# A change to a kernel

A Trainium2 kernel in Tile. Each change is traced through the code before it is run; then its result is given, and at the end why.

## The inputs

From the reference program:

~~~python
kernel_name = 'mk_gnn_resnorm_d1_gnn_128_8f17db'
def setup_inputs(seed: int = 0):
    np.random.seed(seed)
    _w = jnp.asarray
    def _rec_inputs():
        import jax
        import jax.numpy as jnp
        _gk = jax.random.key(seed)
        x = -0.0008691 + 1 * jax.random.normal(jax.random.fold_in(_gk, 1), (50000, 128), jnp.float32)
        _s = jax.random.randint(jax.random.fold_in(_gk, 2), (800000,), 0, 50000, jnp.int32)
        _d = jax.random.randint(jax.random.fold_in(_gk, 3), (800000,), 0, 50000, jnp.int32)
        _loop = jnp.arange(50000, dtype=jnp.int32)
        src = jnp.concatenate([_s, _d, _loop])
        dst = jnp.concatenate([_d, _s, _loop])
        _o = jnp.argsort(dst, stable=True)
        src = src[_o]
        dst = dst[_o]
        edge_type_2 = jax.random.randint(jax.random.fold_in(_gk, 12), (1650000,), 0, 2, jnp.int32)
        return x, src, dst, edge_type_2
    x, src, dst, edge_type_2 = _rec_inputs()
    def _L0_gnn_setup():
        import jax, jax.numpy as jnp
        import numpy as np
        IN_DIM = 128
        OUT_DIM = 128
        N_NODES = 10000
        N_EDGES = 640000
        key = jax.random.key(seed)
        ks = jax.random.split(key, 9)
        X = jax.random.normal(ks[0], (N_NODES, IN_DIM), dtype=jnp.float32)
        edge_index = jax.random.randint(ks[1], (2, N_EDGES), 0, N_NODES, dtype=jnp.int64)
        edge_types = jax.random.randint(ks[2], (N_EDGES,), 0, 2, dtype=jnp.int64)
        s = 1.0 / np.sqrt(IN_DIM)
        W_data = jax.random.uniform(ks[3], (OUT_DIM, IN_DIM), minval=-s, maxval=s, dtype=jnp.float32)
        b_data = jax.random.uniform(ks[4], (OUT_DIM,), minval=-s, maxval=s, dtype=jnp.float32)
        W_control = jax.random.uniform(ks[5], (OUT_DIM, IN_DIM), minval=-s, maxval=s, dtype=jnp.float32)
        b_control = jax.random.uniform(ks[6], (OUT_DIM,), minval=-s, maxval=s, dtype=jnp.float32)
        W_self = jax.random.uniform(ks[7], (OUT_DIM, IN_DIM), minval=-s, maxval=s, dtype=jnp.float32)
        b_self = jax.random.uniform(ks[8], (OUT_DIM,), minval=-s, maxval=s, dtype=jnp.float32)
        return {'X': X, 'edge_index': edge_index, 'edge_types': edge_types, 'W_data': W_data, 'b_data': b_data, 'W_control': W_control, 'b_control': b_control, 'W_self': W_self, 'b_self': b_self}
    _L0_gnn_all = _L0_gnn_setup()
    _L0_gnn_in = {k: v for k, v in _L0_gnn_all.items() if k in ('W_data', 'b_data', 'W_control', 'b_control', 'W_self', 'b_self', )}
    del _L0_gnn_all
    return {
        "x": x,
        "src": src,
        "dst": dst,
        "edge_type_2": edge_type_2,
        "L0_gnn_W_data": _L0_gnn_in["W_data"],
        "L0_gnn_b_data": _L0_gnn_in["b_data"],
        "L0_gnn_W_control": _L0_gnn_in["W_control"],
        "L0_gnn_b_control": _L0_gnn_in["b_control"],
        "L0_gnn_W_self": _L0_gnn_in["W_self"],
        "L0_gnn_b_self": _L0_gnn_in["b_self"],
    }
~~~

## The kernel

This version passes the check below. Parts that the changes do not touch are left out, as marked.

~~~python
import numpy as np
from contextlib import ExitStack
import concourse.bacc as bacc
import concourse.bass as bass
import concourse.tile as tile
from concourse import mybir
from concourse._compat import with_exitstack
from concourse.bass_utils import run_bass_kernel_spmd
from concourse.masks import make_identity
F32 = mybir.dt.float32
BF16 = mybir.dt.bfloat16
U8 = mybir.dt.uint8
I32 = mybir.dt.int32
AF = mybir.ActivationFunctionType
ALU = mybir.AluOpType
AX = mybir.AxisListType
SP = mybir.EngineType.SP
ACT = mybir.EngineType.Activation
DVE = mybir.EngineType.DVE
N = 50000
D = 128
ROW = 4 * D
E = 1650000
P = 128
EPS = 1e-5
CH = 128
DST_PAD = 65536
R = 14
W = 64
Q = 2
PASS = 7
B = 124
C = R * Q
F = 53
LATE = 10
FX = LATE + F
R1 = R + 1
H = R + 1
C1 = Q * R1
SIZES = [P] * R
SIZE = sum(SIZES)
CE = Q * SIZE
S = 80
LOAD = 28
BE = CE + Q * (F + S)
NBLK = 2 + (E + LATE - CE) // BE
REST = E + LATE - CE - (NBLK - 2) * BE
REST_ROWS = [min(n, max(0, REST - q * SIZE - sum(SIZES[:r]))) for q in range(Q) for r, n in enumerate(SIZES)]
RCH = sum(n > 0 for n in REST_ROWS)
assert len(SIZES) == R and sum(REST_ROWS) == REST
GB = 10
GROUPS = -(-NBLK // GB)
GC = GB * C1
AHEAD = 2
SLOTS = 5
FAR = 4
ALONE = 2 * (FAR + 1)
RAHEAD = 5
LOOP = 2048.0
COLS = 256
LANE = 32
STACK = 2 * LANE + GB
U = 35
CPP = -(-(-(-E // CH) + U) // P)
NCH = CPP * P
EPAD = NCH * CH
BIG = 16384.0
NB = 125
BLOCKS = N // NB
G = 8
BGROUPS = BLOCKS // G
QB = -(-BLOCKS // P)
assert NB * BLOCKS == N and G * BGROUPS == BLOCKS and (QB * P) % G == 0 and NCH < BIG
TBL = GROUPS * GB
GS = GB * Q
PAD = 16
SPAN = 8
WIDE = SPAN * B
WG = -(-NBLK // SPAN)
CLAMPED = "it was clamped to this"
def plain(b):
    return b == 0 or b >= NBLK - 1
def row_bcast(ap, n=P):
    return bass.AP(tensor=ap.tensor, offset=ap.offset, ap=[[0, n], *ap.ap])
def straight(ctx, tc, c, x, x_t, edges_t, edges_f, edges_1, dst_first, first_p, out):
    nc = tc.nc
    keep = ctx.enter_context(tc.tile_pool(name="keep", bufs=1))
    keep_ps = ctx.enter_context(tc.tile_pool(name="keep_ps", bufs=1, space=bass.MemoryType.PSUM))
    eds = ctx.enter_context(tc.tile_pool(name="eds", bufs=2))
    ohp = ctx.enter_context(tc.tile_pool(name="ohp", bufs=AHEAD + 1))
    gat = ctx.enter_context(tc.tile_pool(name="gat", bufs=SLOTS))
    one = ctx.enter_context(tc.tile_pool(name="one", bufs=ALONE))
    fil = ctx.enter_context(tc.tile_pool(name="fil", bufs=2))
    stp = ctx.enter_context(tc.tile_pool(name="stp", bufs=3))
    ps = ctx.enter_context(tc.tile_pool(name="ps", bufs=2, space=bass.MemoryType.PSUM))
    ps_r = ctx.enter_context(tc.tile_pool(name="ps_r", bufs=1, space=bass.MemoryType.PSUM))
    ps_l = ctx.enter_context(tc.tile_pool(name="ps_l", bufs=1, space=bass.MemoryType.PSUM))
    ps_o = ctx.enter_context(tc.tile_pool(name="ps_o", bufs=1, space=bass.MemoryType.PSUM))
    ctx.enter_context(tc.manual_schedule())
    idx0 = keep.tile([P, C1], I32, name="idx0")
    nc.sync.dma_start(idx0, edges_t[:, :C1])
    num = keep.tile([P, 2 * W], F32, name="num")
    nc.gpsimd.iota(num, pattern=[[1, 2 * W]], base=0, channel_multiplier=0,
                   allow_small_or_imprecise_dtypes=True)
    FILL = Q * FX + C1
    small = keep_ps.tile([P, 2 * W + FX + 2 * FILL + 2], F32, name="small")
    num_ps, rank_no_ps = small[:, :2 * W], small[:, 2 * W:2 * W + FX]
    lists = [small[:, 2 * W + FX + i * FILL:][:, :FILL] for i in range(2)]
    sums_at = [small[:Q * FX, 2 * W + FX + 2 * FILL + i:][:, :1] for i in range(2)]
    ones_b = keep.tile([P, P], BF16, name="ones_b")
    nc.vector.memset(ones_b, 1.0)
    below = keep.tile([P, P], BF16, name="below")
    nc.gpsimd.affine_select(out=below, in_=ones_b, pattern=[[1, P]], compare_op=ALU.is_gt, fill=0.0,
                            base=0, channel_multiplier=-1)
    nc.vector.tensor_copy(num_ps, num)
    rank_no = keep.tile([P, FX], F32, name="rank_no")
    nc.vector.tensor_scalar(rank_no, num[:, :FX], -LOOP - LATE, None, op0=ALU.add)
    nc.vector.tensor_copy(rank_no_ps, rank_no)
    node_no = keep.tile([Q * FX, 2 * P], F32, name="node_no")
    nc.gpsimd.iota(node_no, pattern=[[1, 2 * P]], base=1, channel_multiplier=0,
                   allow_small_or_imprecise_dtypes=True)
    to_row = keep.tile([P, 2, P], BF16, name="to_row")
    nc.vector.memset(to_row, 0.0)
    for t in range(2):
        nc.vector.memset(to_row[:, t, t:t + 1], 1.0)
    bias = keep.tile([3, D], F32, name="bias")
    for i, b in enumerate((c["b_data"], c["b_ctrl"], c["b_self"])):
        nc.scalar.dma_start(bias[i:i + 1, :], row_bcast(b, 1))
    own_w = keep.tile([P, 2 * D], F32, name="own_w")
    nc.vector.tensor_copy(own_w[:, :D], c["wselfT"])
    nc.vector.tensor_copy(own_w[:, D:], c["ident"])
    ones_f = keep.tile([P, 1], F32, name="ones_f")
    nc.vector.memset(ones_f, 1.0)
    runs = keep.tile([P, 4, PAD + GS + 1], F32, name="runs")
    nc.vector.memset(runs, 0.0)
    fills_f = keep.tile([P, 1], F32, name="fills_f")
    nc.vector.memset(fills_f, float(F))
    last_f = keep.tile([P, 1], F32, name="last_f")
    nc.vector.memset(last_f, float(COLS - 1))
    row_of = keep.tile([STACK, GB], BF16, name="row_of")
    nc.vector.memset(row_of, 0.0)
    for m in range(3):
        nc.vector.tensor_scalar(row_of[m * LANE:m * LANE + GB, :], c["ident"][:GB, :GB], float(COLS ** m), None, op0=ALU.mult)
    loads = {}
    col_g, rk_g, stay_g, cb_g, vp_g, late_g = {}, {}, {}, {}, {}, {}
    stats = keep.tile([P, 2, 2, GROUPS], F32, name="stats")
    nc.vector.memset(stats, 0.0)
    most = keep.tile([P, GROUPS], F32, name="most")
    one_g, off_g = {}, {}
    def offsets(g):
        off = eds.tile([GB * Q, S], I32, name="off")
        nc.vector.tensor_scalar(off, one_g.pop(g), float(ROW), float((N - 1) * ROW), op0=ALU.mult, op1=ALU.min)
        off_g[g] = off
    def load_edges(g):
        t = eds.tile([P, 3, GB, C1], I32, name="sdt", bufs=1)
        nc.sync.dma_start(t.rearrange("p m b c -> p (m b c)"), edges_t[:, g * 3 * GC:(g + 1) * 3 * GC])
        f = eds.tile([GB, 3, Q * FX], I32, name="sdt_f", bufs=1)
        nc.sync.dma_start(f.rearrange("b m f -> b (m f)"), edges_f[g * GB:(g + 1) * GB, :])
        one = eds.tile([GB * Q, S], I32, name="sd1", bufs=1)
        nc.sync.dma_start(one, edges_1[g * GB * Q:(g + 1) * GB * Q, :])
        one_g[g] = one
        loads[g] = {n: t[:, m] for m, n in enumerate("sdt")} | {n + "f": f[:, m] for m, n in enumerate("sdt")}
    load_edges(0)
    BL = TBL
    first_i = keep.tile([P, BL, Q], I32, name="first_i")
    nc.sync.dma_start(first_i.rearrange("p b q -> p (b q)"), row_bcast(dst_first))
    base = keep.tile([P, BL, 1], F32, name="base")
    nc.vector.tensor_scalar(base, first_i[:, :, 0:1], 0.0, float(N - B), op0=ALU.max, op1=ALU.min)
    nc.vector.memset(base[:, 0:1, :], 0.0)
    nc.vector.memset(base[:, NBLK - 1:, :], float(N - B))
    before = keep.tile([P, BL, 1], F32, name="before")
    nc.vector.tensor_scalar(before, base, -1.0, None, op0=ALU.add)
    begin = keep.tile([P, BL, Q], F32, name="begin")
    nc.vector.tensor_tensor(begin, first_i, base.to_broadcast([P, BL, Q]), op=ALU.subtract)
    nc.vector.tensor_scalar(begin, begin, 0.0, float(B - W), op0=ALU.max, op1=ALU.min)
    two_p = keep.tile([GB, 2, Q * GROUPS], I32, name="two_p")
    nc.sync.dma_start(two_p, first_p.rearrange("b (m g) -> b m g", m=2))
    base_p = keep.tile([GB, Q * GROUPS], F32, name="base_p")
    nc.vector.tensor_scalar(base_p, two_p[:, 1, :], 0.0, float(N - B), op0=ALU.max, op1=ALU.min)
    begin_p = keep.tile([GB, Q * GROUPS], F32, name="begin_p")
    nc.vector.tensor_tensor(begin_p, two_p[:, 0, :], base_p, op=ALU.subtract)
    nc.vector.tensor_scalar(begin_p, begin_p, 0.0, float(B - W), op0=ALU.max, op1=ALU.min)
    nc.vector.tensor_tensor(begin_p, begin_p, base_p, op=ALU.add)
    nc.vector.tensor_tensor(begin, begin, base.to_broadcast([P, BL, Q]), op=ALU.add)
    wide = keep.tile([1, WG, SPAN], F32, name="wide")
    bases_f = keep.tile([1, WG * SPAN], F32, name="bases_f")
    first_of_span = bases_f.rearrange("o (w s) -> o w s", s=SPAN)
    within = keep.tile([1, WG, SPAN], F32, name="within")
    at_i = keep.tile([1, WG * SPAN, 4], I32, name="at_i")
    base_i = keep.tile([1, WG, 2 * SPAN], I32, name="base_i")
    shift = keep.tile([1, NBLK], F32, name="shift")
    def block_numbers():
        nc.vector.memset(bases_f, float(N - B))
        nc.vector.tensor_copy(bases_f[:, :NBLK], base[0:1, :NBLK, 0])
        nc.vector.tensor_scalar(wide, first_of_span[:, :, 0:1].to_broadcast([1, WG, SPAN]), float(N - WIDE), None, op0=ALU.min)
# ... lines 196 to 204 left out
    RING = 3
    sums = [keep.tile([P, 3, 2 * B], F32, name=f"sums{i}") for i in range(RING)]
    def clear_sums():
        for t in sums:
            nc.vector.memset(t, 0.0)
            nc.vector.memset(t[0:3, 2, :], 1.0)
            nc.vector.memset(t[0:2, 2, :], 0.0)
    def columns_of(d, t, first, name):
        nz = eds.tile(list(d.shape), F32, name="nz" + name, bufs=1)
        one = ones_f[:d.shape[0], :, None] if len(d.shape) == 3 else ones_f[:d.shape[0], :]
        nc.vector.scalar_tensor_tensor(nz, t, 0.0, one.to_broadcast(list(d.shape)), op0=ALU.not_equal, op1=ALU.mult)
        rel = eds.tile(list(d.shape), F32, name="rel" + name, bufs=1)
        for r, a, f in first(rel, d):
            nc.vector.tensor_tensor(r, a, f, op=ALU.subtract)
        col = eds.tile(list(d.shape), F32, name="col" + name, bufs=1 if name else 2)
        nc.vector.scalar_tensor_tensor(col, nz, float(W), rel, op0=ALU.mult, op1=ALU.add)
        return col, rel, nz
    def check(d, rel, at, name):
        chk = eds.tile(list(d.shape), F32, name="chk" + name, bufs=1)
        nc.vector.scalar_tensor_tensor(chk, d, float(DST_PAD), rel, op0=ALU.is_lt, op1=ALU.mult)
        axes = AX.XY if len(d.shape) == 3 else AX.X
        nc.vector.tensor_reduce(at[0], chk, axes, ALU.min)
        nc.vector.tensor_reduce(at[1], chk, axes, ALU.max)
    def packed(src, col):
        lim = eds.tile(list(col.shape), F32, name="lim", bufs=1)
        nc.vector.scalar_tensor_tensor(lim, col, 0.0, last_f[:, :, None].to_broadcast(list(col.shape)),
                                       op0=ALU.max, op1=ALU.min)
        v = eds.tile(list(col.shape), F32, name="v")
        nc.vector.scalar_tensor_tensor(v, src, float(COLS), lim, op0=ALU.mult, op1=ALU.add)
        return v
    def columns(g):
        for _ in column_steps(g):
            pass
    def column_steps(g):
# ... lines 239 to 242 left out
        def first_of(rel, d):
            yield (rel.rearrange(steps, r=R1), d.rearrange(steps, r=R1),
                   first[:, :, :, None].to_broadcast([P, GB, Q, R1]))
        def first_of_f(rel, d):
            each = "b (q f) -> b q f"
            yield (rel.rearrange(each, f=FX), d.rearrange(each, f=FX),
                   begin_p.rearrange("b (q g) -> b q g", q=Q)[:, :, g:g + 1].to_broadcast([GB, Q, FX]))
        h = eds.tile([P, GB, Q, H], BF16, name="h_loop", bufs=1)
# ... lines 251 to 256 left out
        rank = ps_r.tile([P, GB * Q, H], F32, name="rank")
# ... lines 258 to 262 left out
        col_f, rel_f, _ = columns_of(a["df"], a["tf"], first_of_f, "_f")
        check(a["df"], rel_f, [stats[:GB, 1, m, g:g + 1] for m in range(2)], "_f")
        v = packed(a["s"], col)
        v_f = eds.tile([STACK, Q * FX], BF16, name="v_f")
        nc.vector.memset(v_f, 0.0)
        hi = eds.tile([GB, Q * FX], I32, name="hi", bufs=1)
        nc.vector.tensor_single_scalar(hi, a["sf"], COLS.bit_length() - 1, op=ALU.logical_shift_right)
        low = eds.tile([GB, Q * FX], F32, name="low", bufs=1)
# ... lines 271 to 277 left out
        cb = eds.tile([P, GB, C1], F32, name="cb")
        nc.vector.scalar_tensor_tensor(cb, nz, float(P), a["d"], op0=ALU.mult, op1=ALU.add)
        nc.vector.tensor_tensor(cb, cb, before[:, g * GB:(g + 1) * GB, :].to_broadcast([P, GB, C1]), op=ALU.subtract)
        rk = eds.tile([P, GB, C1], F32, name="rk")
        of_step = rk.rearrange("p b (q r) -> p (b q) r", r=R1)
        nc.vector.scalar_tensor_tensor(of_step, hs_[:, :, :R1], -LOOP, rank[:, :, :R1], op0=ALU.mult, op1=ALU.add)
        at = Q if g == 0 else 0
        n = (min((g + 1) * GB, NBLK - 1) - g * GB) * Q
        up, low = runs[:, :2], runs[:, 2:]
        nc.vector.scalar_tensor_tensor(up[:, 0, PAD + 1:], rank[:, :, R], -1.0, fills_f.to_broadcast([P, GS]),
                                       op0=ALU.mult, op1=ALU.add)
        if g == 0:
            nc.vector.memset(up[:, 0, PAD:PAD + 1 + at], 0.0)
        else:
            nc.vector.tensor_tensor(up[:, 0, PAD:PAD + 1], late_g[g - 1][:, GS:], late_g[g - 1][:, GS:], op=ALU.max)
        by, i = 1, 0
        while by <= GS:
            nc.vector.tensor_tensor(up[:, 1 - i, PAD:], up[:, i, PAD:], up[:, i, PAD - by:PAD + GS + 1 - by], op=ALU.add)
            by, i = 2 * by, 1 - i
        total = up[:, i, PAD:]
        yield
        least, by, i = up[:, i, :], 1, 0
        while by <= GS:
            nc.vector.tensor_tensor(low[:, i, PAD:], least[:, PAD:], least[:, PAD - by:PAD + GS + 1 - by], op=ALU.min)
            least, by, i = low[:, i, :], 2 * by, 1 - i
        late = eds.tile([P, GS + 1], F32, name="late")
        nc.vector.tensor_tensor(late, total, least[:, PAD:], op=ALU.subtract)
        late_g[g] = late
        if n > at:
            nc.vector.tensor_reduce(most[:, g:g + 1], late[:, at + 1:n + 1], AX.X, ALU.max)
        else:
            nc.vector.memset(most[:, g:g + 1], 0.0)
        nc.vector.tensor_tensor(of_step, of_step, late[:, :GS, None].to_broadcast([P, GS, R1]), op=ALU.subtract)
        stay = eds.tile([P, GB, C1], F32, name="stay")
        nc.vector.scalar_tensor_tensor(stay, rk, F - LOOP, v, op0=ALU.is_ge, op1=ALU.mult)
        col_g[g], rk_g[g], stay_g[g], cb_g[g], vp_g[g] = col, rk, stay, cb, v_f
        if g == GROUPS - 1:
            idxs[NBLK - 1] = a["s"][:, NBLK - 1 - g * GB, :]
    def spread(b):
        if plain(b):
            return
        g, i = divmod(b, GB)
        vf = lists[b % 2][:, :Q * FX]
        nc.tensor.matmul(vf, row_of[:, i:i + 1].to_broadcast([STACK, P]), vp_g[g], start=True, stop=True)
    def fill(b):
        if plain(b):
            return
        g, i = divmod(b, GB)
        two = lists[b % 2]
        vf, cb = two[:, :Q * FX], two[:, Q * FX:]
        nc.vector.tensor_copy(cb, cb_g[g][:, i, :])
        m = fil.tile([P, C1, FX], F32, name="m", bufs=1)
        nc.vector.tensor_tensor(m, rk_g[g][:, i, :, None].to_broadcast([P, C1, FX]),
                                rank_no_ps[:, None, :].to_broadcast([P, C1, FX]), op=ALU.is_equal)
        new = fil.tile([P, C1, FX], F32, name="new", bufs=1)
        nc.vector.tensor_tensor(new.rearrange("p (q r) f -> p q r f", r=R1), m.rearrange("p (q r) f -> p q r f", r=R1),
                                vf.rearrange("p (q f) -> p q f", f=FX)[:, :, None, :].to_broadcast([P, Q, R1, FX]),
                                op=ALU.mult)
        v = fil.tile([P, C1], F32, name="v_new")
        nc.vector.tensor_reduce(v, new, AX.X, ALU.add)
        vi = fil.tile([P, C1], I32, name="vi")
        nc.vector.tensor_tensor(vi, v, stay_g[g][:, i, :], op=ALU.add)
        idx = fil.tile([P, C1], I32, name="idx", bufs=RAHEAD + 2)
        nc.vector.tensor_single_scalar(idx, vi, COLS.bit_length() - 1, op=ALU.logical_shift_right)
        nc.vector.scalar_tensor_tensor(col_g[g][:, i, :], idx, -float(COLS), vi, op0=ALU.mult, op1=ALU.add)
        idxs[b] = idx
        old = fil.tile([P, C1, FX], F32, name="new", bufs=1)
        nc.vector.tensor_tensor(old, m, cb[:, :, None].to_broadcast([P, C1, FX]), op=ALU.mult)
        by = fil.tile([P, Q, FX], BF16, name="by")
        with nc.allow_low_precision(reason="whole numbers below 256, one of them not 0"):
            nc.vector.tensor_reduce(by, old.rearrange("p (q r) f -> p q f r", r=R1), AX.X, ALU.add)
        bys[b] = by
    def left_out_columns(b):
        if not plain(b):
            pc = sums_at[b % 2]
            nc.tensor.matmul(pc, bys.pop(b).rearrange("p q f -> p (q f)"), ones_b[:, 0:1], start=True, stop=True)
            pcs[b] = pc
    def left_out_matrix(b):
        if not plain(b):
            z = fil.tile([Q * FX, 2, P], BF16, name="z", bufs=RAHEAD + 1)
            at = fil.tile([Q * FX, 1], F32, name="at")
            nc.vector.tensor_copy(at, pcs.pop(b))
            nc.vector.tensor_scalar(z.rearrange("p t n -> p (t n)"), node_no, at, None, op0=ALU.is_equal)
            zs[b] = z
    def left_out_numbers(b):
        if not plain(b):
            z = zs.pop(b)
            pl = ps_l.tile([P, 3, P], F32, name="pl")
            nc.tensor.matmul(pl[:, :2, :].rearrange("p t n -> p (t n)"), ones_b[:Q * FX, :],
                             z.rearrange("p t n -> p (t n)"), start=True, stop=True)
            for t in range(2):
                nc.tensor.matmul(pl[:, 2, :], to_row[:Q * FX, t, :], z[:, t, :], start=t == 0, stop=t == 1)
            pls[b] = pl
    def left_out_rows(b):
        if not plain(b):
            rows = pls[b][:, :2, :B]
            nc.vector.tensor_tensor(rows, rows, xTs[b][:, None, :].to_broadcast([P, 2, B]), op=ALU.mult)
    def chunks_of(b, q):
        n = RCH if b == NBLK - 1 else C if b < NBLK else 0
        return range(q * R, max(q * R, min((q + 1) * R, n)))
    def column(k):
        return k // R * R1 + k % R
    def steps_of(b):
        return [q for q in range(Q) if len(chunks_of(b, q))]
    def passes_of(b):
        of = 2 if b == NBLK - 1 else PASS
        for p in range(C // of):
            q = p * of // R
            yield q, [k for k in chunks_of(b, q) if k // of == p]
    idxs = {0: idx0}
    bys, pcs, zs, pls, bases = {}, {}, {}, {}, {}
    ys, ohs, cnts, accs, xTs, pos, hs, mvs, sds, os_ = {}, {}, {}, {}, {}, {}, {}, {}, {}, {}
    x_t_bytes = x_t.bitcast(U8)
    out_bytes = out.rearrange("n d -> (n d)").bitcast(U8)
    wides, places = {}, {}
    def window(b):
        if b % SPAN:
            return
        n = min(SPAN, NBLK - b)
        w = b // SPAN
        _, regs = nc.values_load_multi_w_load_instructions(
            base_i[0:1, w, :1 + n], engines=[SP], min_val=0, max_val=(N - B) * ROW,
            skip_runtime_bounds_check_because=CLAMPED)
        for i in range(n):
            bases[b + i] = regs[1 + i]
        at = nc.s_assert_within(regs[0], 0, (N - WIDE) * 4, skip_runtime_bounds_check_because=CLAMPED)
        xw = stp.tile([P, WIDE], F32, name="xw")
        nc.sync.dma_start(xw.bitcast(U8), x_t_bytes[:, bass.ds(at, 4 * WIDE)])
        wides[w] = xw
    def positions(b):
        _, regs = nc.values_load_multi_w_load_instructions(
            at_i[0:1, b, :], engines=[DVE], min_val=0, max_val=WIDE - B, skip_runtime_bounds_check_because=CLAMPED)
        tops = [B - W] * Q + [B, WIDE - B]
        places[b] = [nc.s_assert_within(r, 0, top, skip_runtime_bounds_check_because=CLAMPED)
                     for r, top in zip(regs, tops)]
        xT = stp.tile([P, B], F32, name="xT", bufs=5)
        nc.vector.tensor_copy(xT, wides[b // SPAN][:, bass.ds(places[b][3], B)])
        xTs[b] = xT
    def onehot(b):
        g, i = divmod(b, GB)
        oh = ohp.tile([P, C1, 2 * W], F32, name="oh")
        nc.vector.tensor_tensor(oh, col_g[g][:, i, :, None].to_broadcast([P, C1, 2 * W]),
                                num_ps[:, None, :].to_broadcast([P, C1, 2 * W]), op=ALU.is_equal)
        ohs[b] = oh
    def counts(b):
        cnt = ohp.tile([P, Q, 2 * W], BF16, name="cnt")
        with nc.allow_low_precision(reason="whole numbers up to R1"):
            nc.vector.tensor_reduce(cnt, ohs[b].rearrange("p (q r) w -> p q w r", r=R1), AX.X, ALU.add)
        cnts[b] = cnt
    landed = [tc.alloc_semaphore(f"landed{i}") for i in range(SLOTS)]
    seen = [0] * SLOTS
    pass_no = [0]
    x_rows = x.bitcast(U8)
    def gathers(b, ks):
        i = pass_no[0] % SLOTS
        pass_no[0] += 1
        y = gat.tile([P, R, D], F32, name="y")
        for k in ks:
            r = REST_ROWS[k] if b == NBLK - 1 else SIZES[k % R]
            copy = nc.gpsimd.indirect_dma_start(
                out=y[:r, k % R, :].bitcast(U8), out_offset=None, in_=x_rows,
                in_offset=bass.IndirectOffsetOnAxis(ap=idxs[b][:r, column(k):column(k) + 1], axis=0))
            copy.then_inc(landed[i], 16)
            tc.no_tile_sem_insts.add(copy.ins.name)
            tc.add_to_no_dep_group(f"rows{b}_{ks[0]}", copy.ins)
        seen[i] += 16 * len(ks)
        wait = nc.tensor.wait_ge(landed[i], seen[i])
        tc.declare_fence(wait.ins, group=f"rows{b}_{ks[0]}")
        return y
    x_bytes = x.rearrange("n d -> (n d)").bitcast(U8)
    alone = [tc.alloc_semaphore(f"alone{i}") for i in range(ALONE)]
    got = [0] * ALONE
    alone_no = [0]
    singles = {}
    def single_rows(b):
        if plain(b):
            return
        g, i = divmod(b, GB)
        for q in range(Q):
            j = alone_no[0] % ALONE
            alone_no[0] += 1
            y = one.tile([S, D], F32, name="y1")
            for s0 in range(0, S, LOAD):
                n = min(LOAD, S - s0)
                at = i * Q + q
                _, regs = nc.values_load_multi_w_load_instructions(
                    off_g[g][at:at + 1, s0:s0 + n], engines=[ACT if q else SP], min_val=0, max_val=(N - 1) * ROW,
                    skip_runtime_bounds_check_because=CLAMPED)
                for k, r in enumerate(regs):
                    r = nc.s_assert_within(r, 0, (N - 1) * ROW, skip_runtime_bounds_check_because=CLAMPED)
                    copy = (nc.scalar if q else nc.sync).dma_start(y[s0 + k:s0 + k + 1, :].bitcast(U8),
                                               x_bytes[bass.ds(r, ROW)].rearrange("(p e) -> p e", e=ROW))
                    copy.then_inc(alone[j], 16)
                    tc.no_tile_sem_insts.add(copy.ins.name)
                    tc.add_to_no_dep_group(f"single{b}_{q}", copy.ins)
            got[j] += 16 * S
            singles[b, q] = y, alone[j], got[j]
    def products(b, q, ks):
        of_step = chunks_of(b, q)
        if b == NBLK - 1:
            ys[b, q] = gathers(b, ks)
        elif ks[0] == of_step[0]:
            ys[b, q] = gathers(b, of_step)
        y = ys[b, q]
        if ks[0] == 0:
            accs[b] = ps.tile([P, Q, 3, W], F32, name="acc")
        acc = accs[b][:, q]
        for k in ks:
            r = REST_ROWS[k] if b == NBLK - 1 else SIZES[k % R]
            nc.tensor.matmul(acc[:, :2, :].rearrange("p t w -> p (t w)"), y[:r, k % R, :], ohs[b][:r, column(k), :],
                             start=k == of_step[0], stop=k == of_step[-1] and plain(b))
        if ks[-1] == of_step[-1] and not plain(b):
            y, landed_1, n = singles.pop((b, q))
            wait = nc.tensor.wait_ge(landed_1, n)
            tc.declare_fence(wait.ins, group=f"single{b}_{q}")
            nc.tensor.matmul(acc[:, :2, :].rearrange("p t w -> p (t w)"), y, ohs[b][:S, q * R1 + R, :], start=False, stop=True)
        if ks[-1] == of_step[-1] and q == steps_of(b)[-1]:
            for t in range(2):
                nc.tensor.matmul(accs[b][:, :q + 1, 2, :], to_row[:, t, :], cnts[b][:, :q + 1, t * W:(t + 1) * W],
                                 start=t == 0, stop=t == 1)
    def add(b, q):
        part = sums[b % RING][:, :, bass.ds(places[b][q], W)]
        nc.vector.tensor_tensor(part, accs[b][:, q], part, op=ALU.add)
    def add_all(b):
        for q in steps_of(b):
            add(b, q)
        accs.pop(b)
    def begin_sums(b):
        part = sums[b % RING][:, :, :B]
        if b == 0:
            return
        old = sums[(b - 1) % RING][:, :, bass.ds(places[b][2], B)]
        if plain(b):
            nc.vector.tensor_copy(part, old)
        else:
            nc.vector.tensor_tensor(part, pls.pop(b)[:, :, :B], old, op=ALU.add)
    def own_part(b):
        both = ps_o.tile([B, 2, D], F32, name="po")
        nc.tensor.matmul(both.rearrange("b t d -> b (t d)"), xTs.pop(b), own_w, start=True, stop=False)
        pos[b] = both
    def layer(b):
        if b not in pos:
            own_part(b)
        a = sums[b % RING]
        po = pos[b][:, 0, :]
        nc.tensor.matmul(po, a[0:3, 2, :B], bias, start=False, stop=False)
        for t in range(2):
            nc.tensor.matmul(po, a[:, t, :B], c["wmsgT"][:, t * D:(t + 1) * D], start=False, stop=t == 1)
    def moments(b):
        h = stp.tile([B, D], F32, name="h", bufs=4)
        po = pos.pop(b)
        nc.vector.tensor_copy(h, po[:, 1, :])
        nc.vector.scalar_tensor_tensor(h, po[:, 0, :], 0.0, h, op0=ALU.max, op1=ALU.add)
        st = stp.tile([B, 6], F32, name="st")
        nc.vector.bn_stats(st, h)
        bs = together(b)
        if b == bs[0]:
            mvs[b] = stp.tile([B, 2, 2], F32, name="mv")
        mv = mvs[bs[0]][:, b - bs[0], :]
        nc.vector.bn_aggr(mv, st)
        hs[b] = h
    def together(b):
        return range(b, b + 1) if b == NBLK - 1 else range(b // 2 * 2, min(b // 2 * 2 + 2, NBLK - 1))
    def pair(b):
        return together(b) if b == together(b)[-1] else ()
    def root(bs):
        sd = stp.tile([B, 2], F32, name="sd")
        nc.scalar.activation(sd[:, :len(bs)], mvs[bs[0]][:, :len(bs), 1], AF.Sqrt, bias=c["eps"][:B, :])
        sds[bs[0]] = sd
    def store(bs):
        mv = mvs.pop(bs[0])
        rstd = stp.tile([B, 2], F32, name="rstd")
        nc.vector.reciprocal(rstd[:, :len(bs)], sds.pop(bs[0])[:, :len(bs)])
        for i, b in enumerate(bs):
            o = stp.tile([B, D], F32, name="o", bufs=8)
            nc.vector.tensor_scalar(o, hs.pop(b), mv[:, i, 0:1], rstd[:, i:i + 1], op0=ALU.subtract, op1=ALU.mult)
            os_[b] = o
    def store_rows(b):
        rows = out_bytes[bass.ds(bases.pop(b), B * ROW)].rearrange("(p e) -> p e", e=ROW)
        nc.sync.dma_start(rows, os_.pop(b).bitcast(U8))
    def find_bad():
        ones = keep.tile([P, 1], F32, name="ones")
        nc.vector.memset(ones, 1.0)
        mm = keep.tile([P, 2], F32, name="mm")
        nc.vector.tensor_reduce(mm[:, 0:1], stats[:, :, 0, :], AX.XY, ALU.min)
        nc.vector.tensor_reduce(mm[:, 1:2], stats[:, :, 1, :], AX.XY, ALU.max)
        bad = keep.tile([P, 3], F32, name="bad")
        latest = keep.tile([P, 1], F32, name="latest")
        nc.vector.tensor_reduce(latest, most, AX.X, ALU.max)
        nc.vector.tensor_scalar(bad[:, 2:3], latest, float(LATE), None, op0=ALU.is_gt)
        nc.vector.tensor_scalar(bad[:, 0:1], mm[:, 0:1], 0.0, None, op0=ALU.is_lt)
        nc.vector.tensor_scalar(bad[:, 1:2], mm[:, 1:2], float(W), None, op0=ALU.is_ge)
        gap = keep.tile([1, 5], F32, name="gap")
        nc.vector.tensor_reduce(gap[:, 3:4], within.rearrange("o w s -> o (w s)")[:, :NBLK], AX.X, ALU.min)
        nc.vector.tensor_reduce(gap[:, 4:5], within.rearrange("o w s -> o (w s)")[:, :NBLK], AX.X, ALU.max)
        nc.vector.tensor_scalar(gap[:, 3:4], gap[:, 3:4], 0.0, None, op0=ALU.is_lt)
        nc.vector.tensor_scalar(gap[:, 4:5], gap[:, 4:5], float(WIDE - B), None, op0=ALU.is_gt)
        nc.vector.tensor_reduce(gap[:, 0:1], shift, AX.X, ALU.min)
        nc.vector.tensor_reduce(gap[:, 1:2], shift, AX.X, ALU.max)
        nc.vector.tensor_scalar(gap[:, 0:1], gap[:, 0:1], 0.0, None, op0=ALU.is_lt)
        nc.vector.tensor_scalar(gap[:, 1:2], gap[:, 1:2], float(B), None, op0=ALU.is_gt)
        pb = ps_o.tile([B, 2, D], F32, name="po")[:, 0, :]
        nc.tensor.matmul(pb[:3, 0:1], bad, ones, start=True, stop=True)
        both = keep.tile([3, 1], F32, name="both")
        nc.vector.tensor_copy(both, pb[:3, 0:1])
        pc = ps_o.tile([B, 2, D], F32, name="po")[:, 0, :]
        nc.tensor.matmul(pc[:1, 0:1], both, ones[:3, 0:1], start=True, stop=True)
        nc.vector.tensor_copy(gap[:, 2:3], pc[:1, 0:1])
        total = keep.tile([1, 1], F32, name="total")
        nc.vector.tensor_reduce(total, gap, AX.X, ALU.add)
        nc.vector.tensor_copy(c["bad"], total)
    columns(0)
    spread(1)
    fill(1)
    block_numbers()
    window(0)
    onehot(0)
    counts(0)
    left_out_columns(1)
    left_out_matrix(1)
    positions(0)
    clear_sums()
    spread(2)
    fill(2)
    for b in range(1, AHEAD):
        onehot(b)
        counts(b)
    for b in range(1, FAR):
        single_rows(b)
    made, fresh = 2, [2]
    ready = []
    for b in range(NBLK):
        if b == NBLK - 2:
# ... lines 611 to 623 left out
        if i == GB - 3 and g + 2 < GROUPS:
            load_edges(g + 2)
        due, fresh = fresh, range(made + 1, min(b + RAHEAD, made + (2 if b > GB // 2 else 1), NBLK - 1) + 1)
        made += len(fresh)
        for f in fresh:
# ... lines 629 to 649 left out
        for q, (step, ks) in enumerate(passes_of(b)):
# ... lines 651 to 676 left out
            if q == 3 and b > 0 and pair(b - 1):
                root(pair(b - 1))
            if q == 3 and len(ready) > (0 if b % 2 else 2):
                store_rows(ready.pop(0))
    b = NBLK - 1
# ... lines 682 to 687 left out
def general(ctx, tc, c, x, src, dst, etype, out):
    nc = tc.nc
    ident, eps, wmsgT, wselfT = c["ident"], c["eps"], c["wmsgT"], c["wselfT"]
    const = ctx.enter_context(tc.tile_pool(name="gen", bufs=1))
    dram = ctx.enter_context(tc.tile_pool(name="dram", bufs=1, space=bass.MemoryType.DRAM))
    table = dram.tile([N, 2 * D], F32, name="table")
    cext = dram.tile([2, NCH], F32, name="cext")
    bounds = dram.tile([2, QB * P], I32, name="bounds")
    node = const.tile([P, NB], F32, name="node")
    nc.gpsimd.iota(node, pattern=[[1, NB]], base=0, channel_multiplier=0,
                   allow_small_or_imprecise_dtypes=True)
    base = const.tile([P, BLOCKS], F32, name="base")
    nc.gpsimd.iota(base, pattern=[[NB, BLOCKS]], base=0, channel_multiplier=0,
                   allow_small_or_imprecise_dtypes=True)
    bmsg = const.tile([P, 2, D], F32, name="bmsg")
    bself = const.tile([P, D], F32, name="bself")
    nc.sync.dma_start(bmsg[:, 0, :], row_bcast(c["b_data"]))
    nc.sync.dma_start(bmsg[:, 1, :], row_bcast(c["b_ctrl"]))
    nc.sync.dma_start(bself, row_bcast(c["b_self"]))
    first_t = const.tile([1, QB * P], I32, name="first_t")
    last_t = const.tile([1, QB * P], I32, name="last_t")
    most_t = const.tile([1, QB * P // G], I32, name="most_t")
    with tc.tile_pool(name="tab", bufs=2) as tab, \
            tc.tile_pool(name="rng", bufs=2) as rng, \
            tc.tile_pool(name="rng1", bufs=1) as rng1, \
            tc.tile_pool(name="tab_ps", bufs=2, space=bass.MemoryType.PSUM) as tab_ps:
        cmm = rng1.tile([P, 2, CPP], F32, name="cmm")
        dst_c = dst.rearrange("(p c e) -> p c e", p=P, e=CH)
        PART = 26
        for c0 in range(0, CPP, PART):
            c1 = min(c0 + PART, CPP)
            d_sb = rng.tile([P, PART, CH], I32, name="d_sb")
# ... lines 720 to 723 left out
        lo = rng1.tile([P, QB], F32, name="lo")
        hi = rng1.tile([P, QB], F32, name="hi")
        nc.gpsimd.iota(lo, pattern=[[P * NB, QB]], base=0, channel_multiplier=NB,
                       allow_small_or_imprecise_dtypes=True)
        nc.vector.tensor_scalar(hi, lo, float(NB), None, op0=ALU.add)
        PIECES = 8
        W = NCH // PIECES
        part_f = rng1.tile([P, QB, PIECES], F32, name="part_f")
        part_l = rng1.tile([P, QB, PIECES], F32, name="part_l")
        for i in range(PIECES):
            ext = rng.tile([P, 2, W], F32, name="ext")
            for m in range(2):
                nc.scalar.dma_start(ext[:, m, :], row_bcast(cext[m, i * W:(i + 1) * W]))
            num_f = rng.tile([P, W], F32, name="num_f")
            nc.gpsimd.iota(num_f, pattern=[[1, W]], base=i * W - int(BIG), channel_multiplier=0,
                           allow_small_or_imprecise_dtypes=True)
            num_l = rng.tile([P, W], F32, name="num_l")
            nc.gpsimd.iota(num_l, pattern=[[1, W]], base=i * W + 1, channel_multiplier=0,
                           allow_small_or_imprecise_dtypes=True)
            for q in range(QB):
                s_f = rng.tile([P, W], F32, name="s_f")
# ... lines 745 to 747 left out
                s_l = rng.tile([P, W], F32, name="s_l")
# ... lines 749 to 751 left out
        fl = rng1.tile([P, 2, QB], F32, name="fl")
        nc.vector.tensor_reduce(fl[:, 0, :], part_f, AX.X, ALU.min)
        nc.vector.tensor_reduce(fl[:, 1, :], part_l, AX.X, ALU.max)
        fl_i = rng1.tile([P, 2, QB], I32, name="fl_i")
# ... lines 756 to 762 left out
        span = rng1.tile([1, QB * P], F32, name="span")
        nc.vector.tensor_tensor(span, last_t, first_t, op=ALU.subtract)
        nc.vector.tensor_reduce(most_t, span.rearrange("o (g j) -> o g j", j=G), AX.X, ALU.max)
        J = 10
        rows = P * J
        def messages(x_sb, y_sb, np_, js):
            for j0 in range(0, js, 2):
                n = min(2, js - j0)
                pt = tab_ps.tile([P, 2, P], F32, name="pt")
                for j in range(n):
                    nc.tensor.transpose(pt[:, j, :np_], x_sb[:np_, j0 + j, :], ident[:np_, :np_])
                xT = tab.tile([P, 2, P], F32, name="xT")
                nc.scalar.copy(xT[:, :n, :np_], pt[:, :n, :np_])
                py = tab_ps.tile([P, 2, 2 * D], F32, name="py")
# ... lines 777 to 780 left out
        for r0 in range(0, N, rows):
            n = min(rows, N - r0)
            np_, js = (P, J) if n == rows else (n, 1)
            assert np_ <= P
            x_sb = tab.tile([P, J, D], F32, name="x_sb")
            nc.sync.dma_start(x_sb[:np_, :js, :],
                              x[r0:r0 + n, :].rearrange("(p j) d -> p j d", j=js))
            y_sb = tab.tile([P, J, 2 * D], F32, name="y_sb")
            messages(x_sb, y_sb, np_, js)
            nc.sync.dma_start(table[r0:r0 + n, :].rearrange("(p j) d -> p j d", j=js),
                              y_sb[:np_, :js, :])
    table_rows = table.rearrange("n (t d) -> (n t) d", t=2)
    grp = ctx.enter_context(tc.tile_pool(name="grp", bufs=2))
    idxp = ctx.enter_context(tc.tile_pool(name="idxp", bufs=G))
    ohp = ctx.enter_context(tc.tile_pool(name="ohp", bufs=2))
    gat = ctx.enter_context(tc.tile_pool(name="gat", bufs=2 * U))
    ps = ctx.enter_context(tc.tile_pool(name="ps", bufs=2, space=bass.MemoryType.PSUM))
    ps_t = ctx.enter_context(tc.tile_pool(name="ps_t", bufs=2, space=bass.MemoryType.PSUM))
    CHUNK_OK = "the search for it gives no other number"
    def unit(first, lo_col, acc_ps, started):
        def load(ap, name):
            t = idxp.tile([P, U], I32, name=name)
            nc.sync.dma_start(t, ap[bass.ds(first * CH, U * CH)].rearrange("(p k) -> p k", k=U))
            return t
        s, t, d = load(src, "s"), load(etype, "t"), load(dst, "d")
        ctl = idxp.tile([P, U], F32, name="ctl")
        nc.vector.tensor_scalar(ctl, t, 0.0, None, op0=ALU.not_equal)
        idx = idxp.tile([P, U], I32, name="idx")
        nc.vector.scalar_tensor_tensor(idx, s, 2.0, ctl, op0=ALU.mult, op1=ALU.add)
        rel = idxp.tile([P, U], F32, name="rel")
        nc.vector.tensor_scalar(rel, d, lo_col, None, op0=ALU.subtract)
        oh = ohp.tile([P, U, NB], F32, name="oh")
        nc.vector.tensor_tensor(oh, rel[:, :, None].to_broadcast([P, U, NB]),
                                node[:, None, :].to_broadcast([P, U, NB]), op=ALU.is_equal)
        for k in range(U):
            y = gat.tile([P, D], F32, name="y")
            nc.gpsimd.indirect_dma_start(
                out=y, out_offset=None, in_=table_rows,
                in_offset=bass.IndirectOffsetOnAxis(ap=idx[:, k:k + 1], axis=0))
            nc.tensor.matmul(acc_ps, oh[:, k, :], y, start=not started and k == 0, stop=k == U - 1)
    with tc.For_i(0, BGROUPS, 1) as g:
        x_g = grp.tile([NB, G, D], F32, name="x_g")
        nc.scalar.dma_start(x_g, x[bass.ds(g * (G * NB), G * NB), :].rearrange("(j p) d -> p j d", p=NB))
        lo_g = grp.tile([P, G], F32, name="lo_g")
        nc.vector.tensor_copy(lo_g, base[:, bass.ds(g * G, G)])
        acc = grp.tile([NB, G, D], F32, name="acc")
        for j in range(G):
            first = nc.values_load(first_t[0:1, bass.ds(g * G + j, 1)], engines=[SP], min_val=0,
                                   max_val=NCH - U, skip_runtime_bounds_check_because=CHUNK_OK)
            px = ps_t.tile([P, NB], F32, name="px")
            nc.tensor.transpose(px, x_g[:, j, :], ident[:NB, :NB])
            xT_b = grp.tile([P, NB], F32, name="xT_b")
            nc.scalar.copy(xT_b, px)
            pa = ps.tile([NB, D], F32, name="pa")
# ... lines 835 to 839 left out
        with tc.If(most > U):
            with tc.For_i(0, G, 1) as j:
                lo_j = grp.tile([P, 1], F32, name="lo_j")
# ... lines 843 to 848 left out
                with tc.For_i(f + U, e, U) as c:
                    pr = ps.tile([NB, D], F32, name="pr")
# ... lines 851 to 854 left out
        h = grp.tile([NB, G, D], F32, name="h")
        nc.vector.scalar_tensor_tensor(h, acc, 0.0, x_g, op0=ALU.max, op1=ALU.add)
        mv = grp.tile([NB, G, 2], F32, name="mv")
        for j in range(G):
            st = grp.tile([NB, 6], F32, name="st")
            nc.vector.bn_stats(st, h[:, j, :])
            nc.vector.bn_aggr(mv[:, j, :], st)
        sd = grp.tile([NB, G], F32, name="sd")
        nc.scalar.activation(sd, mv[:, :, 1], AF.Sqrt, bias=eps[:NB, :])
        rstd = grp.tile([NB, G], F32, name="rstd")
        nc.vector.reciprocal(rstd, sd)
        o = grp.tile([NB, G, D], F32, name="o")
        for j in range(G):
            nc.vector.tensor_scalar(o[:, j, :], h[:, j, :], mv[:, j, 0:1], rstd[:, j:j + 1],
                                    op0=ALU.subtract, op1=ALU.mult)
        nc.sync.dma_start(out[bass.ds(g * (G * NB), G * NB), :].rearrange("(j p) d -> p j d", p=NB), o)
@with_exitstack
def gnn_resnorm(
# ... lines 873 to 891 left out
):
    nc = tc.nc
    const = ctx.enter_context(tc.tile_pool(name="const", bufs=1))
    ident = const.tile([P, P], F32, name="ident")
    make_identity(nc, ident)
    eps = const.tile([P, 1], F32, name="eps")
    nc.vector.memset(eps, EPS)
    wmsgT = const.tile([P, 2 * D], F32, name="wmsgT")
    wselfT = const.tile([P, D], F32, name="wselfT")
    w_all = const.tile([P, 3, D], F32, name="w_all")
    with tc.tile_pool(name="wts_ps", bufs=3, space=bass.MemoryType.PSUM) as wts_ps:
        for i, (w, o) in enumerate(((w_data, wmsgT[:, :D]), (w_ctrl, wmsgT[:, D:]), (w_self, wselfT))):
            w_sb = w_all[:, i, :]
            nc.scalar.dma_start(w_sb, w)
            pw = wts_ps.tile([P, D], F32, name="pw")
            nc.tensor.transpose(pw, w_sb, ident)
            nc.scalar.copy(o, pw)
    bad = const.tile([1, 1], I32, name="bad")
# ... lines 910 to 918 left out
_FLOATS = ["x", "L0_gnn_W_data", "L0_gnn_b_data", "L0_gnn_W_control", "L0_gnn_b_control",
           "L0_gnn_W_self", "L0_gnn_b_self"]
def kernel(**inputs):
# ... lines 922 to 956 left out
    ap = {k: nc.dram_tensor(f"in_{k}", a.shape, mybir.dt.from_np(a.dtype), kind="ExternalInput").ap()
          for k, a in arrays.items()}
    out = nc.dram_tensor("out_0", (N, D), F32, kind="ExternalOutput").ap()
# ... lines 960 to 967 left out
~~~

## The check

Each version is built for the chip and then run in the instruction-level simulator with its race detector on. The run must end, and the outputs must be finite and agree with the reference within bounds. A version can fail by a data race, a semaphore race, a deadlock, NaN or inf, wrong values, a read of memory that it has not written, or a refusal by the build. The simulator fills memory that was never written with NaN and refuses most reads of bytes that still belong to an earlier tile. Tile gives a tile its slot at its first write; tiles of one tag take their slots in the order in which the code first writes them, while other ready work may be reordered; a deadlock over slots is found when the kernel is built.

## Change 1, to the kernel above

~~~diff
--- before.py
+++ after.py
@@ -55,6 +55,8 @@
 SLOTS = 5
 FAR = 4
 ALONE = 2 * (FAR + 1)
+LAG = 1
+MARKS = 8
 RAHEAD = 5
 LOOP = 2048.0
 COLS = 256
@@ -428,11 +430,24 @@
     seen = [0] * SLOTS
     pass_no = [0]
     x_rows = x.bitcast(U8)
+    issued = [tc.alloc_semaphore(f"issued{q}") for q in range(Q)]
+    issued_no, asked, marks = [0] * Q, [0] * Q, {}
+    def mark(q):
+        (nc.scalar if q else nc.sync).sem_inc(issued[q], 1)
+        issued_no[q] += 1
+    def pace(b, k):
+        q = k % Q
+        if (b + LAG, q) in marks:
+            n = marks[b + LAG, q] + MARKS * k // C
+            if n > asked[q]:
+                nc.gpsimd.wait_ge(issued[q], n)
+                asked[q] = n
     def gathers(b, ks):
         i = pass_no[0] % SLOTS
         pass_no[0] += 1
         y = gat.tile([P, R, D], F32, name="y")
         for k in ks:
+            pace(b, k)
             r = REST_ROWS[k] if b == NBLK - 1 else SIZES[k % R]
             copy = nc.gpsimd.indirect_dma_start(
                 out=y[:r, k % R, :].bitcast(U8), out_offset=None, in_=x_rows,
@@ -457,6 +472,7 @@
             j = alone_no[0] % ALONE
             alone_no[0] += 1
             y = one.tile([S, D], F32, name="y1")
+            marks[b, q] = issued_no[q]
             for s0 in range(0, S, LOAD):
                 n = min(LOAD, S - s0)
                 at = i * Q + q
@@ -470,6 +486,8 @@
                     copy.then_inc(alone[j], 16)
                     tc.no_tile_sem_insts.add(copy.ins.name)
                     tc.add_to_no_dep_group(f"single{b}_{q}", copy.ins)
+                    if (s0 + k + 1) * MARKS % S == 0:
+                        mark(q)
             got[j] += 16 * S
             singles[b, q] = y, alone[j], got[j]
     def products(b, q, ks):
~~~

### Trace

1. The diff, hunk by hunk.
   - Constants: `LAG = 1` and `MARKS = 8` are added. No buffer is touched.
   - Before `gathers`: two semaphores `issued0` and `issued1`, the Python state `issued_no`, `asked`, `marks`, and the helpers `mark` and `pace`.
   - In `gathers`: `pace(b, k)` runs before each indirect copy on the GpSimd queue.
   - In `single_rows`: `marks[b, q] = issued_no[q]` is set before the loads.
   - In `single_rows`: after some row copies, `mark(q)` puts a `sem_inc` on SP (q = 0) or ACT (q = 1).
   - No tile, pool tag, PSUM bank, shape or operand index changes.

2. Names and scope. `pace` reads `C`, the module constant `C = R * Q` = 28; the lower-case `c` in `straight` is a different name. `marks`, `issued_no` and `asked` are mutated as containers, so no `nonlocal` is needed. `single_rows` is defined later in the same function and sees them. `mark` and `marks` are distinct. In `single_rows`, `k` comes from `enumerate(regs)` and `s0` from the outer loop, so `s0 + k + 1` is the number of rows issued so far. This closes.

3. How many increments does one call make? The loads are s0 = 0, 28, 56 with n = 28, 28, 24, since `S = 80` and `LOAD = 28`. The count `s0 + k + 1` runs from 1 to 80. The condition `(s0 + k + 1) * MARKS % S == 0` is 8·count mod 80 = 0, which holds at 10, 20, ..., 80. That is 8 marks per (b, q), equal to `MARKS`.
   Block 1 records `marks[1, q]` = 0 and leaves `issued_no[q]` at 8. Block 2 records 8 and leaves 16. Block b records 8(b - 1).

4. Can a wait ask for more than is ever issued? `n = marks[b + LAG, q] + MARKS * k // C` by hand for block 0, with q = k % 2:
   - k = 0 to 3 give 0, not above `asked`, so no wait is emitted.
   - k = 4 gives 32 // 28 = 1, so GpSimd waits for `issued0` ≥ 1; k = 5 gives 40 // 28 = 1, a wait on `issued1`.
   - k = 14 gives 112 // 28 = 4; k = 15 gives 120 // 28 = 4.
   - k = 26 gives 208 // 28 = 7, and k = 27 gives 216 // 28 = 7.
   
   The largest offset is 7, against 8 marks. Block 1 asks for 8 at k = 0, which is the whole of its predecessor's set, then up to 15 of 16. Every asked value has a matching increment in the code.

5. The last trips. `CE` is 3584 and `BE` is 3584 + 2·133 = 3850. With E + LATE - CE = 1646426 the quotient is 427, so NBLK = 429. Blocks 1 to 427 are not plain and total 3416 marks per queue. For b = 427 the key is (428, q); `single_rows(428)` returns at `if plain(b)` before the new assignment, so the key is absent and `pace` emits nothing. For b = 428 the key (429, q) cannot exist either. No wait is left without a source at the tail.
   Is 3416 too large a value for a semaphore? `alone` already climbs by 1280 per use over about 85 uses per semaphore, past 100000, so the new counts are small beside it.

6. Can GpSimd wait on something that waits on GpSimd? The wait is built only if `(b + LAG, q) in marks`. That key is written inside `single_rows(b + 1)`, and by the time any other function runs, the whole call has returned and all 8 increments have been written. So each new wait names increments earlier in the code, and `ctx.enter_context(tc.manual_schedule())` governs this body.
   What stands in front of those increments on SP and ACT?
   - The slot of `y1`: `ALONE` = 10 gives five blocks of two, so block b + 1 reuses the slots of block b - 4, freed by the closing matmul of b - 4. That matmul waits on `landed` for gathers of b - 4, earlier on the GpSimd queue than gathers of b.
   - `off_g`, made on VectorE before the singles read it.
   - SP's `window`, `load_edges` and `store_rows`, and ACT's `root`: those written before the singles depend on work written earlier still.
   
   All edges run back in code order, so there is no cycle in the printed lines.

7. Where are the singles called? The prelude calls `single_rows(b)` for b = 1 to 3, so block 0 finds (1, q). The loop's call sits in left-out lines. Its exact place is not needed for safety: if the call for block b + `LAG` came after the gathers of block b, the key would be absent and the wait would not be built.

8. Does the wait in the middle of a gather group disturb the slot of `y`? `gat.tile` is called before the loop and the slot is taken at the first copy. `pace` at k = 0 precedes that copy, while a later one, such as k = 4, falls between copies. All copies still increment `landed[i]` by 16, `seen[i] += 16 * len(ks)` is unchanged, and the TensorE wait with `declare_fence` still follows the loop. Delaying a copy cannot make the 224 arrive early, so this closes on `seen[i]`.

9. Is `issued[q]` a semaphore race? Its only incrementer is one queue: SP for q = 0, ACT for q = 1. Its only waiter is GpSimd, with non-decreasing thresholds and no clear in the printed body. The n-th increment is always the same `sem_inc`, since one sequencer handles them in its program order.
   SP may run ahead, past n, before GpSimd waits; a ≥ wait is still met only once the same n-th increment has happened. The new semaphores are not shared with DMA, so the rule that DMA increments go by 16 does not apply.

10. Does any data rely on the mark? The Trainium skill's PSUM page warns that an increment on a sequencer-only instruction is not a completion signal, so a mark after ten `dma_start` lines says only that they were dispatched. What does GpSimd read after the wait? Indices from `idxs[b]` and rows of `x_rows`, neither of which is written by the singles. The consumer of `y1` still does `nc.tensor.wait_ge(landed_1, n)` with n = `got[j]`, and `got[j] += 16 * S` is untouched. The weak signal is therefore used for pacing only.

11. Neighbours on each engine. On SP and ACT the increment sits between row copies whose address registers are already loaded; it writes no register or memory. On GpSimd the wait sits before an indirect copy and holds no tile. Semaphores: two more beside 5 `landed`, 10 `alone` and the scheduler's 27, against the 256 on the core, of which some are reserved. SBUF and PSUM do not grow.
   One thing stays open: the increments are not added to `tc.no_tile_sem_insts`, as the copies are. Nothing consumes data from them, so no printed line requires a second update there; the builder's handling is not shown.

12. Weighing. No wrong-data path was found, since all old completion waits remain. Deadlock was the leading candidate and closes on `if (b + LAG, q) in marks` together with the maximum offset 7 against 8 marks. The riskiest new access is `nc.gpsimd.wait_ge(issued[q], n)`, met by the ordered increments from `mark(q)` on a single queue. The residue is how the builder takes a bare `sem_inc`. The version is expected to pass.

Verdict before the run: it passes the check (chance of passing: 82 in 100).

### Result

The version passed the check. It also gave the right result on a Trainium2 chip.

## Why change 1 passed

A near version failed with a semaphore race:

~~~text
SemaphoreRace: Pool (I-2346) waits for semaphore $106 alone1 >= 32, which can be met by Activation (I-678) (incremented it to 16), Activation (I-679) (incremented it to 32) and also by Activation (I-683) (incremented it to 96), Activation (I-684) (incremented it to 112): on hardware the wait may pass after either.
~~~

From that version to this one:

~~~diff
--- before.py
+++ after.py
@@ -57,4 +57,5 @@
 ALONE = 2 * (FAR + 1)
 LAG = 1
+MARKS = 8
 RAHEAD = 5
 LOOP = 2048.0
@@ -430,9 +431,16 @@
     pass_no = [0]
     x_rows = x.bitcast(U8)
+    issued = [tc.alloc_semaphore(f"issued{q}") for q in range(Q)]
+    issued_no, asked, marks = [0] * Q, [0] * Q, {}
+    def mark(q):
+        (nc.scalar if q else nc.sync).sem_inc(issued[q], 1)
+        issued_no[q] += 1
     def pace(b, k):
         q = k % Q
-        if (b + LAG, q) in singles:
-            _, landed_1, n = singles[b + LAG, q]
-            nc.gpsimd.wait_ge(landed_1, n - 16 * (S - S * k // C))
+        if (b + LAG, q) in marks:
+            n = marks[b + LAG, q] + MARKS * k // C
+            if n > asked[q]:
+                nc.gpsimd.wait_ge(issued[q], n)
+                asked[q] = n
     def gathers(b, ks):
         i = pass_no[0] % SLOTS
@@ -465,4 +473,5 @@
             alone_no[0] += 1
             y = one.tile([S, D], F32, name="y1")
+            marks[b, q] = issued_no[q]
             for s0 in range(0, S, LOAD):
                 n = min(LOAD, S - s0)
@@ -478,4 +487,6 @@
                     tc.no_tile_sem_insts.add(copy.ins.name)
                     tc.add_to_no_dep_group(f"single{b}_{q}", copy.ins)
+                    if (s0 + k + 1) * MARKS % S == 0:
+                        mark(q)
             got[j] += 16 * S
             singles[b, q] = y, alone[j], got[j]
~~~

The place most easily broken is GpSimd's new mid-stream wait on how far the single-row loads of block `b + LAG` have got.

The near version paced on `landed_1`, which the row DMAs raise by 16 each. For block 0 and k = 1 its threshold is 1280 - 16 * (80 - 80 // 28) = 32, on `alone1`. That is the wait named in the message: I-678 and I-679 in issue order, or I-683 and I-684, can supply the 32. The deciding rule comes from the message, and the Trainium skill's DMA page agrees: completion is not FIFO per issuing engine, and an intermediate value does not say which bytes landed.

Here `nc.gpsimd.wait_ge(issued[q], n)` waits on a semaphore raised only by `(nc.scalar if q else nc.sync).sem_inc(issued[q], 1)`. One queue raises each semaphore, in program order, so only the n-th increment reaches n. No DMA touches it.

The mark says only that rows were issued. That suffices, because GpSimd reads nothing the singles write; the consumer still has `nc.tensor.wait_ge(landed_1, n)` at the full count, 1280 more per use.

Deadlock closes on `if (b + LAG, q) in marks` and a largest offset of 27 * 8 // 28 = 7 against 8 marks.

The trace in hindsight. The forecast was right. Step 9 decided it: one incrementing queue per semaphore, rising thresholds and no DMA share. Step 4 supplied the counts and step 10 the reason a dispatch-only mark is enough. Recounted: 8 marks per block and queue, offsets 0 to 7, 429 blocks, 3416 marks per queue, 224 per full gather group.

The result settles the doubt left in step 11 for this kernel: a bare `sem_inc` outside `tc.no_tile_sem_insts` builds and runs. Steps 6 and 7 rest partly on the left-out loop that calls `single_rows`; the pass shows no cycle there.

To carry over. When a wait is added to pace one queue by another's DMAs, check that its threshold is not a partial count of DMA completions of which an uncounted one is ordered neither after the wait nor after the counted ones. A count raised by one issuing queue in program order can be waited on part-way, but, where that queue has not waited for its DMAs before the increment, only for pacing, since it then does not show that data landed.
